# A change to a kernel

A Trainium2 kernel in raw Bass. Each change is traced through the code before it is run; then its result is given, and at the end why.

## The inputs

From the reference program:

~~~python
kernel_name = 'mk_metaformer_d2_conv_nhwc512_r4_b62b75'
~~~

The reference program's inputs, by name, type and shape:

~~~text
x: float32 [2, 16, 64, 128]
L0_conv_pos_bias: float32 [8, 64, 7]
L0_conv_W_qkv: float32 [128, 384]
L0_conv_W_out: float32 [128, 128]
L0_ffn_gate_w: float32 [8, 128]
L0_ffn_gate_b: float32 [8]
L0_ffn_sw1: float32 [2, 512, 128]
L0_ffn_sb1: float32 [2, 512]
L0_ffn_sw2: float32 [2, 128, 512]
L0_ffn_sb2: float32 [2, 128]
L0_ffn_rw1: float32 [8, 512, 128]
L0_ffn_rb1: float32 [8, 512]
L0_ffn_rw2: float32 [8, 128, 512]
L0_ffn_rb2: float32 [8, 128]
L1_conv_mask: float32 [1, 16, 1, 64, 64]
L1_conv_Wq: float32 [128, 128]
L1_conv_bq: float32 [128]
L1_conv_Wk: float32 [128, 128]
L1_conv_bk: float32 [128]
L1_conv_Wv: float32 [128, 128]
L1_conv_bv: float32 [128]
L1_conv_Wp: float32 [128, 128]
L1_conv_bp: float32 [128]
L1_conv_pos_bias: float32 [8, 64, 64]
L1_ffn_gate_w: float32 [8, 128]
L1_ffn_base_w1: float32 [8, 256, 128]
L1_ffn_spline_w1: float32 [8, 256, 128, 8]
L1_ffn_scaler_w1: float32 [8, 256, 128]
L1_ffn_base_w2: float32 [8, 256, 128]
L1_ffn_spline_w2: float32 [8, 256, 128, 8]
L1_ffn_scaler_w2: float32 [8, 256, 128]
L1_ffn_base_w3: float32 [8, 128, 256]
L1_ffn_spline_w3: float32 [8, 128, 256, 8]
L1_ffn_scaler_w3: float32 [8, 128, 256]
~~~

## The kernel

This version passes the check below. Parts that the changes do not touch are left out, as marked.

~~~python
from contextlib import ExitStack
import concourse.bass as bass
import numpy as np
from concourse import mybir
F32 = mybir.dt.float32
U32 = mybir.dt.uint32
F32R = mybir.dt.float32r
I32 = mybir.dt.int32
ACT = mybir.ActivationFunctionType
ALU = mybir.AluOpType
X = mybir.AxisListType.X
P = 128
TOKENS = 2048
TILES = TOKENS // P
GROUP = 4
TURNS = TILES // GROUP
HEADS = 8
DK = 16
PAIRS = HEADS // 2
BLK = 64
# ... lines 21 to 23 left out
EXPERTS = 8
SHARED = 2
FF0 = 512
CH0 = FF0 // P
# ... lines 28 to 39 left out
SLOT_TILES = CHOICES * TOKENS // P + EXPERTS - 1
SPARE = P
PAIRED = CHOICES * TILES
# ... lines 43 to 59 left out
class Count:
    def __init__(self, sem, per_turn, credit=0):
        self.sem, self.per_turn, self.credit = sem, per_turn, credit
    def give_credit(self, eng):
        eng.sem_inc(self.sem, self.credit)
    def wait(self, eng, turn, n):
        eng.wait_ge(self.sem, turn * self.per_turn + (self.credit + n))
class TileCount:
    def __init__(self, sem, times=1, unroll=2, before=2):
        self.sem, self.times, self.unroll = sem, times, unroll
        self.credit = before * times
    def give_credit(self, eng):
        eng.sem_inc(self.sem, self.credit)
    def wait(self, eng, turn, n, part=None):
# ... lines 74 to 76 left out
    def __init__(self, eng, sem, turn=0, per_turn=0, done=0):
        self.eng, self.sem, self.turn, self.per_turn, self.done = eng, sem, turn, per_turn, done
# ... lines 79 to 82 left out
def layer_norm_stats(sb, sem, tag, x_sb, eps, stats=None, arrivals=None):
# ... lines 84 to 90 left out
    def vector(eng):
        if not taken:
            for t in range(TILES):
                if arrivals is not None and t % GROUP == 0:
                    eng.wait_ge(arrivals[t // GROUP], 16)
# ... lines 96 to 110 left out
def attention(nc, sem, tag, x_sb, consts, load, arrived, keys, bias_of, fill, w, eps, next_stats,
              x_stats=None, x_arrivals=None):
    V_BUFFERS = 8
    L_BUFFERS = 3
    ident = consts[:, C_ID:C_ID + P]
    bq, bk, bv, bp = w.get("bq"), w.get("bk"), w.get("bv"), w.get("bp")
    with ExitStack() as own:
        def sb(name, shape, dt=F32):
            return own.enter_context(nc.sbuf_tensor(f"{tag}_{name}", shape, dt))
        def two(name, shape):
            return [sb(f"{name}{i}", shape) for i in range(2)]
        def ps(name, shape):
            return own.enter_context(nc.psum_tensor(f"{tag}_{name}", shape, F32))
# ... lines 124 to 130 left out
        probs = [sb(f"probs{i}", [P, HEADS, keys]) for i in range(L_BUFFERS)]
# ... lines 132 to 139 left out
        ps_S = ps("ps_S", [P, PAIRS, GROUP, P])
        ps_Z = ps("ps_Z", [P, 2, GROUP, P])
# ... lines 142 to 164 left out
        mixed = sem("mixed")
# ... lines 166 to 168 left out
        added = sem("added")
# ... lines 170 to 178 left out
        def after(eng, count, n):
            if n >= 0:
                eng.wait_ge(count, n + 1)
        with nc.Block() as block:
            @block.sync
            def _(eng):
                load(eng)
            @block.tensor
            def _(eng):
# ... lines 188 to 203 left out
                def score(n):
# ... lines 205 to 207 left out
                    for b in range(2):
                        for hp in range(PAIRS):
                            rows = slice(2 * DK * hp, 2 * DK * (hp + 1))
                            mm = eng.matmul(ps_S[:, hp, 0, b * BLK:(b + 1) * BLK],
                                            q_heads[n % 2][rows, b, :, :],
                                            kT[n % 2][rows, b * BLK:(b + 1) * BLK], start=True, stop=True)
                    mm.then_inc(scored, 1)
                @stage
                def turn_probs(n):
                    after(eng, norm_p, n)
                    after(eng, probsT_ok, n - 1)
                    for hp in range(PAIRS):
                        mm = eng.transpose(ps_P[:, hp, :], weights[n % 2][:, 2 * hp:2 * hp + 2, :], ident)
                    mm.then_inc(probs_turned, 1)
                @stage
                def mix(n):
                    after(eng, probsT_ok, n)
                    after(eng, v_ok, n)
                    after(eng, added, n - 1)
                    after(eng, xnT_ok, min(n + MIX - 1, TILES - 1))
                    eng.sem_inc(gate, 1)
                    for hp in range(PAIRS):
                        cols = slice(2 * DK * hp, 2 * DK * (hp + 1))
                        for b in range(2):
                            rows = slice(b * BLK, (b + 1) * BLK)
                            for r in range(2):
                                mm = eng.matmul(ps_Z[cols, b, 0, 0:BLK], v[n % V_BUFFERS][rows, r, cols],
                                                probsT[n % 2][rows, hp, r * BLK:(r + 1) * BLK],
                                                start=(r == 0), stop=(r == 1))
                    mm.then_inc(mixed, 1)
# ... lines 238 to 241 left out
                for i in range(TILES + LAST):
                    score(i - 4)
                    turn_probs(i - 7)
                    mix(i - 1 - MIX)
# ... lines 246 to 249 left out
            def _(eng):
# ... lines 251 to 284 left out
                def copy_v(n):
# ... lines 286 to 288 left out
                    after(eng, mixed, n - V_BUFFERS)
# ... lines 290 to 295 left out
                def exponentials(n):
                    after(eng, shifted, n)
                    e = probs[n % L_BUFFERS][:, :, :]
                    eng.activation(e, e, ACT.Exp).then_inc(exped, 1)
                @stage
                def copy_probs(n):
                    after(eng, probs_turned, n)
                    after(eng, mixed, n - 2)
# ... lines 304 to 316 left out
            def _(eng):
# ... lines 318 to 321 left out
                def subtract_max(n):
                    after(eng, topped, n)
                    after(eng, norm_p, n - L_BUFFERS)
                    eng.tensor_tensor(probs[n % L_BUFFERS][:, :, :], logits[n % L_BUFFERS][:, :, :],
# ... lines 326 to 328 left out
                def normalise(n):
                    after(eng, inv, n)
                    after(eng, probs_turned, n - 2)
                    eng.tensor_tensor(weights[n % 2][:, :, :], probs[n % L_BUFFERS][:, :, 0:BLK],
                                      total[n % L_BUFFERS][:, :].unsqueeze(2).to_broadcast([P, HEADS, BLK]), ALU.mult)\
                       .then_inc(norm_p, 1)
                @stage
                def add_bp(n):
                    after(eng, normed, n)
                    eng.sem_inc(gate, 1)
# ... lines 339 to 345 left out
            def _(eng):
                stats_vector(eng)
                eng.scalar_tensor_tensor(shift[:, :], moments[:, :, 0], -1.0, rstd[:, :], ALU.mult, ALU.mult)\
# ... lines 349 to 352 left out
                if bq is not None:
                    eng.tensor_scalar(q_bias[:, :], half, bq, DK ** -0.5, ALU.mult, ALU.mult)
                eng.tensor_scalar(q_scale[:, :], half, DK ** -0.5, None, ALU.mult).then_inc(ready, 1)
# ... lines 356 to 368 left out
                def row_sums(n):
                    after(eng, exped, n)
                    eng.tensor_reduce(total[n % L_BUFFERS][:, :], probs[n % L_BUFFERS][:, :, :], X, ALU.add)\
# ... lines 372 to 377 left out
                def take_z(n):
                    after(eng, mixed, n)
# ... lines 380 to 386 left out
                def add_out(n):
# ... lines 388 to 390 left out
                    eng.tensor_tensor(x_sb[:, n, :], x_sb[:, n, :], ps_out, ALU.add).then_inc(added, 1)
                @stage
                def measure(n):
                    after(eng, added, n)
                    eng.sem_inc(gate, 1)
# ... lines 396 to 405 left out
class SplineWeights:
# ... lines 407 to 417 left out
    def load(self, eng, e):
        for i in range(self.LOAD_PIECES):
            self.load_piece(eng, e, i)
# ... lines 421 to 439 left out
    def prepare(self, eng, e):
        self.begin(eng, e)
        self.finish(eng, e)
    def prepare_in_pieces(self, eng, e):
        a = e % self.BUFFERS
        first, scal12, last, scal3 = self.views(e)
        eng.wait_ge(self.loaded[a], 16 * self.LOAD_PIECES * (e // self.BUFFERS + 1))
        for c in range(BASES):
            ins = eng.tensor_tensor(first[:, c, :], first[:, c, :], scal12, ALU.mult)
        ins.then_inc(self.scaled[a], 1)
        for k in range(CH1):
            for c in (slice(0, FOLDS), slice(FOLDS, BASES)):
                ins = eng.tensor_tensor(last[:, k, c, :], last[:, k, c, :],
                                        scal3[:, k, :].unsqueeze(1).to_broadcast([P, FOLDS, P]), ALU.mult)
        ins.then_inc(self.scaled[a], 1)
        eng.wait_ge(self.scaled[a], 2 * (e // self.BUFFERS) + 1)
        for c in range(FOLDS):
            ins = eng.tensor_tensor(first[:, c, :], first[:, c, :], first[:, FOLDS + c, :], ALU.subtract)
        ins.then_inc(self.folded[a], 1)
        eng.wait_ge(self.scaled[a], 2 * (e // self.BUFFERS) + 2)
        for k in range(CH1):
            eng.tensor_tensor(last[:, k, 0:FOLDS, :], last[:, k, 0:FOLDS, :], last[:, k, FOLDS:, :],
                              ALU.subtract).then_inc(self.folded[a], 1)
    def begin(self, eng, e):
        a = e % self.BUFFERS
        first, scal12, last, scal3 = self.views(e)
        eng.wait_ge(self.loaded[a], 16 * self.LOAD_PIECES * (e // self.BUFFERS + 1))
        eng.tensor_tensor(first, first, scal12.unsqueeze(1).to_broadcast([P, BASES, 2 * FF1]), ALU.mult)\
           .then_inc(self.scaled[a], 1)
    def finish(self, eng, e):
        a = e % self.BUFFERS
        first, scal12, last, scal3 = self.views(e)
        eng.tensor_tensor(last, last, scal3.unsqueeze(2).to_broadcast([P, CH1, BASES, P]), ALU.mult)\
           .then_inc(self.scaled[a], 1)
        eng.wait_ge(self.scaled[a], 2 * (e // self.BUFFERS) + 1)
        eng.tensor_tensor(first[:, 0:FOLDS, :], first[:, 0:FOLDS, :], first[:, FOLDS:, :], ALU.subtract)\
           .then_inc(self.folded[a], 1)
        eng.wait_ge(self.scaled[a], 2 * (e // self.BUFFERS) + 2)
        for k in range(CH1):
            eng.tensor_tensor(last[:, k, 0:FOLDS, :], last[:, k, 0:FOLDS, :], last[:, k, FOLDS:, :],
                              ALU.subtract).then_inc(self.folded[a], 1)
    def store(self, eng, e):
        for i in range(self.STORE_PIECES):
            self.store_piece(eng, e, i)
# ... lines 484 to 495 left out
def top_two(eng, chain, sb, scores, far, smaller_first, tag):
# ... lines 497 to 503 left out
    for k in range(CHOICES):
        if k == 1:
            chain.after(eng.scalar_tensor_tensor(others[:, :, :], choice[:, 0, :, :], far, scores, ALU.mult, ALU.add))
# ... lines 507 to 509 left out
        chain.after(eng.tensor_tensor(level[:, :, :], level[:, :, :], order, ALU.mult))
# ... lines 511 to 514 left out
def gelu_experts(nc, ctx, x_sb, consts, d, splines, wt, gate, b2, pos1, mask1, s_w, s_small, lane_hot, window_bias,
                 normed_dram, routed_dram, own_sem, to_clear, stats):
    ident = consts[:, C_ID:C_ID + P]
    with ExitStack() as own:
        def sb(name, shape, dt=F32):
            return own.enter_context(nc.sbuf_tensor(f"f0_{name}", shape, dt))
        def ps(name, shape):
            return own.enter_context(nc.psum_tensor(f"f0_{name}", shape, F32))
        sem = own_sem
        ALL = EXPERTS + SHARED
# ... lines 525 to 531 left out
        probs = sb("probs", wide)
        top = sb("top", [P, TILES])
        mix = sb("mix", [P, TILES, ALL])
        mixT = xn[0:ALL, :, :]
        hid = [sb(f"hid{i}", [P, CH0, GROUP * P]) for i in range(2)]
        chosen = sb("chosen", wide)
# ... lines 538 to 545 left out
        before = sb("before", [P, EXPERTS, EXPERTS])
# ... lines 547 to 563 left out
        BACKS = [0, 8, 16, 24, 28, 30, PAIRED]
        slot_h = [sb(f"slot_h{i}", [P, CH0, P]) for i in range(2)]
        slot_y = [sb(f"slot_y{i}", [P, P]) for i in range(Y_BUFFERS)]
        ps_up = [ps(f"ps_up{i}", [P, GROUP * P]) for i in range(3)]
        ps_dn = [ps(f"ps_dn{i}", [P, GROUP, P]) for i in range(3)]
        ps_t = ps("ps_t", [P, GROUP, P])
        ps_lists = ps("ps_lists", [P, GROUP * P])
        ps_g, ps_before, ps_total = (ps_lists[:, i * P:(i + 1) * P].rearrange("p (t e) -> p t e", e=EXPERTS)
                                     for i in range(3))
        ps_slots = ps_lists[:, 3 * P:3 * P + SLOT_TILES + 1]
        turning = [ps_t, ps_dn[0]]
        ps_xT = [ps_t[:, 0, :], ps_lists[:, 0:P]]
# ... lines 576 to 582 stand in the diff
        gated = sem("gated")
        s_shift = sem("s_shift")
        s_exp = sem("s_exp")
        chosen_ok = sem("chosen_ok")
        counted = sem("counted")
        mixed = sem("mixed")
        mixT_mm = sem("mixT_mm")
        mixT_out = sem("mixT_out")
        hot = sem("hot")
        listed = sem("listed")
        lots_ok = sem("lots_ok")
        tokens_ok = sem("tokens_ok")
# ... lines 595 to 600 stand in the diff
        in_up = [sem(f"in_up{i}") for i in range(W_BUFFERS)]
        in_down = [sem(f"in_down{i}") for i in range(W_BUFFERS)]
        in_back = [sem(f"in_back{i}") for i in range(len(BACKS) - 1)]
        out_y = [sem(f"out_y{i}") for i in range(Y_BUFFERS)]
        x_turned = sem("x_turned")
        x_copied = sem("x_copied")
        h_summed = sem("h_summed")
        h_ok = sem("h_ok")
        y_summed = sem("y_summed")
        y_ok = sem("y_ok")
# ... lines 611 to 619 stand in the diff
                for s in to_clear:
                    eng.sem_clear(s)
                eng.wait_ge(normed, TILES)
                eng.dma_start(normed_dram[0:TOKENS, :].rearrange("(t p) c -> p t c", p=P), xn[:, :, :]).then_inc(kept, 16)
                eng.dma_start(normed_dram[TOKENS:, :], xn[:, 0, :]).then_inc(kept, 16)
                lot = {}
                def fetch(n, part, arrived, is_free):
# ... lines 627 to 633 left out
                    with eng.Else():
                        eng.sem_inc(arrived[b], 16)
                def fetch_up(n):
                    if n < SLOT_TILES:
                        lot[n] = eng.value_load(lots[0:1, n:n + 1], min_val=SHARED, max_val=ALL - 1)
# ... lines 639 to 642 left out
                def store(n):
                    if n >= 0:
                        eng.wait_ge(y_ok, n + 1)
                        eng.dma_start(routed_dram[n * P:(n + 1) * P, :], slot_y[n % Y_BUFFERS][:, :])\
# ... lines 647 to 654 stand in the diff
                    fetch_down(n)
                for n in range(SLOT_TILES + 1):
                    fetch_up(n + W_BUFFERS)
# ... lines 658 to 664 stand in the diff
                for g in range(TURNS + 1):
                    if g >= 1:
                        eng.wait_ge(turned_out, g)
                    if g < TURNS:
                        for t in range(GROUP):
                            eng.wait_ge(normed, g * GROUP + t + 1)
                            mm = eng.transpose(turning[g % 2][:, t, :], xn[:, g * GROUP + t, :], ident)
                        mm.then_inc(turned, 1)
                    if g >= 1:
                        for t in range((g - 1) * GROUP, g * GROUP):
                            mm = eng.matmul(ps_g[:, t, :], nT[:, t, :], gate[:, 0:EXPERTS], start=True, stop=True)
                mm.then_inc(gated, 1)
                def go_up(s):
                    a, g = divmod(s, TURNS)
                    eng.wait_ge(s_w[a], 16)
                    for c in range(CH0):
                        i = s * CH0 + c
                        if i >= 3:
                            eng.wait_ge(acted, i + 1 - 3)
                        eng.matmul(ps_up[i % 3][:, :], wt[a][:, c * P:(c + 1) * P],
                                   nT[:, g * GROUP:(g + 1) * GROUP, :], start=True, stop=True).then_inc(up, 1)
                def go_down(s):
                    a, g = divmod(s, TURNS)
                    eng.wait_ge(acted, (s + 1) * CH0)
                    if s >= 3:
                        eng.wait_ge(added, s - 2)
                    if a == 1:
                        eng.wait_ge(mixT_out, g + 1)
                    for t in range(GROUP):
                        for c in range(CH0):
                            mm = eng.matmul(ps_dn[s % 3][:, t, :], hid[s % 2][:, c, t * P:(t + 1) * P],
                                            wt[a][:, FF0 + c * P:FF0 + (c + 1) * P],
                                            start=(c == 0), stop=(c == CH0 - 1 and a == 0))
# ... lines 698 to 703 stand in the diff
                    if g >= 1:
                        eng.wait_ge(mixT_out, g)
                    for t in range(GROUP):
                        mm = eng.transpose(ps_t[0:ALL, t, :], mix[:, g * GROUP + t, :], ident)
                    mm.then_inc(mixT_mm, 1)
                def count():
                    eng.wait_ge(chosen_ok, 1)
                    eng.matmul(ps_before, consts[:, C_UPPER:C_UPPER + P], chosen[:, :, :], start=True, stop=True)
                    eng.matmul(ps_total, consts[:, C_ONES:C_ONES + P], chosen[:, :, :], start=True, stop=True)\
                       .then_inc(counted, 1)
                def list_slots():
                    for i in range(PAIRED):
                        k, t = divmod(i, TILES)
                        eng.wait_ge(hot, i + 1)
# ... lines 718 to 734 stand in the diff
                        if n >= 2:
                            eng.wait_ge(x_copied, n - 1)
                        eng.transpose(ps_xT[n % 2], slot_x[n % X_BUFFERS][:, :], ident).then_inc(x_turned, 1)
                def slot_up(n):
                    if n < SLOT_TILES:
# ... lines 740 to 742 left out
                        if n >= 2:
                            eng.wait_ge(h_ok, n - 1)
                        for c in range(CH0):
                            mm = eng.matmul(ps_h[n % 2][:, c, :], wr[b][:, c * P:(c + 1) * P], slot_xT[n % 2][:, :],
                                            start=True, stop=True)
                        mm.then_inc(h_summed, 1)
                def slot_down(n):
                    if n >= 0:
                        eng.wait_ge(in_down[n % W_BUFFERS], 16 * (n // W_BUFFERS + 1))
                        eng.wait_ge(h_ok, n + 1)
                        if n >= 2:
                            eng.wait_ge(y_ok, n - 1)
                        for c in range(CH0):
                            mm = eng.matmul(ps_y[n % 2], slot_h[n % 2][:, c, :],
# ... lines 757 to 769 stand in the diff
                for g in range(TURNS):
                    eng.wait_ge(turned, g + 1)
                    eng.activation(nT[:, g * GROUP:(g + 1) * GROUP, :], turning[g % 2][:, :, :], ACT.Copy)\
                       .then_inc(turned_out, 1)
                eng.wait_ge(s_shift, 1)
                eng.activation(probs[:, :, :], probs[:, :, :], ACT.Exp).then_inc(s_exp, 1)
                eng.preload_act_table(ACT.Gelu)
                def gelus(s):
                    a = s // TURNS
                    if s >= 2:
                        eng.wait_ge(down, s - 1)
                    for c in range(CH0):
                        i = s * CH0 + c
                        eng.wait_ge(up, i + 1)
                        eng.activation(hid[s % 2][:, c, :], ps_up[i % 3][:, :], ACT.Gelu,
                                       bias=wt[a][:, 2 * FF0 + c:2 * FF0 + c + 1]).then_inc(acted, 1)
                def copy_mix(g):
# ... lines 787 to 801 stand in the diff
                        if n >= 2:
                            eng.wait_ge(h_summed, n - 1)
                        eng.activation(slot_xT[n % 2][:, :], ps_xT[n % 2], ACT.Copy).then_inc(x_copied, 1)
                def slot_gelu(n):
                    if n < SLOT_TILES:
# ... lines 807 to 811 left out
                        for c in range(CH0):
                            ins = eng.activation(slot_h[n % 2][:, c, :], ps_h[n % 2][:, c, :], ACT.Gelu,
                                                 bias=wr[b][:, 2 * FF0 + c:2 * FF0 + c + 1])
                        ins.then_inc(h_ok, 1)
                def copy_y(n):
                    if n >= 0:
# ... lines 818 to 821 left out
                        eng.activation(slot_y[b][:, :], ps_y[n % 2], ACT.Copy).then_inc(y_ok, 1)
                for n in range(2):
                    copy_x(n)
                for n in range(SLOT_TILES + 1):
                    slot_gelu(n)
                    copy_x(n + 2)
                    copy_y(n - 1)
                    if n in STORE:
# ... lines 830 to 835 stand in the diff
                    if n < SLOT_TILES:
                        if n >= X_BUFFERS:
                            eng.wait_ge(h_summed, n - X_BUFFERS + 1)
                        eng.sem_inc(gate_sem, 1)
# ... lines 840 to 842 left out
                def gather_back(m, j):
                    t, k = divmod(m, CHOICES)
                    eng.indirect_dma_start(out=back[m], out_offset=None, in_=routed_dram,
                                           in_offset=bass.IndirectOffsetOnAxis(ap=rows[:, k, t:t + 1], axis=0))\
                       .then_inc(in_back[j], 16)
                eng.wait_ge(kept, 32)
                eng.wait_ge(tokens_ok, 1)
                for n in range(SLOT_TILES):
                    gather(n)
                eng.wait_ge(tokens_ok, 2)
# ... lines 853 to 859 stand in the diff
            def _(eng):
                chain = Chain(eng, s_chain)
                starts = consts[:, C_TILE:C_TILE + SLOT_TILES]
                eng.memset(mix[:, :, 0:SHARED], 1.0)
                eng.memset(goes_on[:, :, 0:1], 0.0)
                eng.memset(goes_on[:, :, 1:], 1.0)
                eng.tensor_scalar(smaller_first[:, :], starts[:, 0:EXPERTS], -1.0, float(EXPERTS * P), ALU.mult, ALU.add)
                stats_vector(eng)
                for t in range(TILES):
                    eng.tensor_scalar(xn[:, t, :], x_sb[:, t, :], moments[:, t, 0:1], rstd[:, t:t + 1],
                                      ALU.subtract, ALU.mult).then_inc(normed, 1)
                splines.prepare(eng, 0)
                eng.wait_ge(gated, 1)
                chain.after(eng.tensor_tensor(probs[:, :, :], ps_g,
                                              gate[:, EXPERTS:].unsqueeze(1).to_broadcast(wide), ALU.add))
# ... lines 875 to 881 stand in the diff
                chain.after(eng.tensor_tensor(probs[:, :, :], probs[:, :, :],
                                              top[:, :].unsqueeze(2).to_broadcast(wide), ALU.mult))
                choice, weight = top_two(eng, chain, sb, probs[:, :, :], -4.0, smaller_first[:, :], "route")
                eng.tensor_tensor(chosen[:, :, :], choice[:, 0, :, :], choice[:, 1, :, :], ALU.add).then_inc(chosen_ok, 1)
                def add_shared(s):
                    eng.wait_ge(down, s + 1)
                    if s >= 1:
                        eng.wait_ge(added, s)
                    g = s % TURNS
# ... lines 891 to 900 stand in the diff
                chain.after(eng.tensor_tensor_scan(upto[:, :, :].rearrange(flat), goes_on[:, :, :].rearrange(flat),
                                                   total[:, :, :].rearrange(flat), 0.0, ALU.mult, ALU.add))
                shape = [P, EXPERTS, TILES]
                chain.after(eng.tensor_tensor(many[:, :, :], upto[:, :, TILES - 1:].to_broadcast(shape),
# ... lines 905 to 907 left out
                chain.after(eng.tensor_tensor(
                    before[:, :, :], tiles_of[:, :].unsqueeze(1).to_broadcast(shape),
                    consts[:, C_EARLIER:C_TILE].rearrange("p (a b) -> p a b", b=EXPERTS), ALU.mult))
                chain.after(eng.tensor_reduce(start[:, :], before[:, :, :], X, ALU.add))
                chain.after(eng.tensor_scalar(start[:, :], start[:, :], float(P), None, ALU.mult))
# ... lines 913 to 919 left out
                chain.after(eng.tensor_tensor(picked[:, :, :, :], choice[:, :, :, :],
                                              base[:, :, :].unsqueeze(1).to_broadcast(pairs), ALU.mult))
# ... lines 922 to 926 left out
                                                     ALU.add, ALU.subtract))
                shape = [P, CHOICES, TILES, SLOT_TILES + 1]
                chain.after(eng.tensor_tensor(in_tile[:, :, :, :], begins[:, :, :].unsqueeze(3).to_broadcast(shape),
                                              consts[:, C_TILE:C_TILE + SLOT_TILES + 1].unsqueeze(1).unsqueeze(1)
# ... lines 931 to 937 stand in the diff
                                      ALU.is_equal).then_inc(hot, 1)
                shape = [P, SLOT_TILES, EXPERTS]
                chain.after(eng.tensor_tensor(begun[:, :, :], start[:, :].unsqueeze(1).to_broadcast(shape),
# ... lines 941 to 970 stand in the diff
                    for m in range(BACKS[j], BACKS[j + 1]):
                        t, k = divmod(m, CHOICES)
                        if k >= 1:
                            eng.wait_ge(measured, m)
                        xt = x_sb[:, t, :]
                        eng.scalar_tensor_tensor(xt, back[m], weight[:, k, t:t + 1], xt, ALU.mult, ALU.add)\
                           .then_inc(measured, 1)
                def measure(j):
                    eng.wait_ge(measured, BACKS[j + 1])
                    for t in range(BACKS[j] // CHOICES, BACKS[j + 1] // CHOICES):
                        ins = eng.bn_stats(stats[:, t, :], x_sb[:, t, :])
                    return ins
                for j in range(len(BACKS) - 1):
# ... lines 984 to 986 left out
def route(sb, sem, x_sb, consts, d, normed_dram, out, tokens, shares, lots, stats, ps_turns, ps_lists, ps_slots,
# ... lines 988 to 999 left out
    chosen = sb("rt_chosen", wide)
# ... lines 1001 to 1006 left out
    before = sb("rt_before", [P, EXPERTS, EXPERTS])
# ... lines 1008 to 1033 left out
    chosen_ok = sem("rt_chosen_ok")
# ... lines 1035 to 1043 left out
    kept = sem("rt_kept")
# ... lines 1045 to 1049 left out
    def sync(eng):
# ... lines 1051 to 1054 left out
        eng.dma_start(normed_dram[0:TOKENS, :].rearrange("(t p) c -> p t c", p=P), xn[:, :, :]).then_inc(kept, 16)
        eng.dma_start(normed_dram[TOKENS:, :], xn[:, 0, :]).then_inc(kept, 16)
    def tensor(eng):
        eng.wait_ge(s_gate, 16)
        for g in range(TURNS + 1):
            if g >= 1:
                eng.wait_ge(turned_out, g)
            if g < TURNS:
                for t in range(GROUP):
                    eng.wait_ge(normed, g * GROUP + t + 1)
                    mm = eng.transpose(ps_turns[g % 2][:, t, :], xn[:, g * GROUP + t, :], ident)
                mm.then_inc(turned, 1)
            if g >= 1:
                for t in range((g - 1) * GROUP, g * GROUP):
                    mm = eng.matmul(ps_g[:, t, :], nT[:, t, :], gate[:, :], start=True, stop=True)
        mm.then_inc(gated, 1)
        eng.wait_ge(chosen_ok, 1)
        eng.matmul(ps_before, consts[:, C_UPPER:C_UPPER + P], chosen[:, :, :], start=True, stop=True)
        eng.matmul(ps_total, consts[:, C_ONES:C_ONES + P], chosen[:, :, :], start=True, stop=True).then_inc(counted, 1)
        eng.wait_ge(entered, 1)
        order = [*range(BY_VECTOR, PAIRED), *range(BY_VECTOR)]
        for i in order:
# ... lines 1077 to 1081 left out
            mm = eng.matmul(ps_slots[:, :], lane_hot[:, i, :], entry[:, k, t, :],
                            start=(i == order[0]), stop=(i == order[-1]))
        mm.then_inc(listed, 1)
    def tensor_shares(eng):
        eng.wait_ge(entered, 2)
        for i in range(PAIRED):
            k, t = divmod(i, TILES)
            mm = eng.matmul(ps_shares[:, :, :], lane_hot[:, i, :], share_entry[:, k, t, :, :],
                            start=(i == 0), stop=(i == PAIRED - 1))
        mm.then_inc(listed, 1)
    def scalar(eng):
        stats_scalar(eng)
        for g in range(TURNS):
            eng.wait_ge(turned, g + 1)
            eng.activation(nT[:, g * GROUP:(g + 1) * GROUP, :], ps_turns[g % 2][:, :, :], ACT.Copy)\
# ... lines 1097 to 1110 left out
    def vector(eng):
# ... lines 1112 to 1115 left out
        eng.tensor_scalar(smaller_first[:, :], starts[:, 0:EXPERTS], -1.0, float(EXPERTS * P), ALU.mult, ALU.add)
        stats_vector(eng)
        for t in range(TILES):
            eng.tensor_scalar(xn[:, t, :], x_sb[:, t, :], moments[:, t, 0:1], rstd[:, t:t + 1],
                              ALU.subtract, ALU.mult).then_inc(normed, 1)
# ... lines 1121 to 1123 left out
        eng.tensor_tensor(chosen[:, :, :], choice[:, 0, :, :], choice[:, 1, :, :], ALU.add).then_inc(chosen_ok, 1)
# ... lines 1125 to 1128 left out
        chain.after(eng.tensor_tensor_scan(upto[:, :, :].rearrange(flat), goes_on[:, :, :].rearrange(flat),
                                           total[:, :, :].rearrange(flat), 0.0, ALU.mult, ALU.add))
# ... lines 1131 to 1135 left out
        chain.after(eng.tensor_tensor(
            before[:, :, :], tiles_of[:, :].unsqueeze(1).to_broadcast(shape),
            consts[:, C_EARLIER:C_TILE].rearrange("p (a b) -> p a b", b=EXPERTS), ALU.mult))
        chain.after(eng.tensor_reduce(start[:, :], before[:, :, :], X, ALU.add))
        chain.after(eng.tensor_scalar(start[:, :], start[:, :], float(P), None, ALU.mult))
# ... lines 1141 to 1147 left out
        chain.after(eng.tensor_tensor(picked[:, :, :, :], choice[:, :, :, :],
                                      base[:, :, :].unsqueeze(1).to_broadcast(pairs), ALU.mult))
# ... lines 1150 to 1161 left out
        eng.tensor_tensor(entry[:, :, :, :], in_tile[:, :, :, :],
                          consts[:, C_TOKEN:C_SPARE].unsqueeze(1).unsqueeze(3).to_broadcast(shape), ALU.mult)\
# ... lines 1164 to 1173 left out
        eng.tensor_scalar(lots[:, :], owner[:, :], -1.0, float(P), ALU.add, ALU.mult).then_inc(lots_ok, 1)
        eng.wait_ge(listed, 1)
        found = ps_slots[:, 0:SLOT_TILES]
        chain.after(eng.tensor_scalar(empty[:, :], found, 0.0, consts[:, C_SPARE:C_END], ALU.is_equal, ALU.mult))
# ... lines 1178 to 1181 left out
        chain.after(eng.tensor_tensor(share[:, 1, :], gap[:, :], share[:, 0, :], ALU.mult))
# ... lines 1183 to 1186 left out
        eng.tensor_tensor(share_entry[:, :, :, 0, :], in_tile[:, :, :, :], high.unsqueeze(3).to_broadcast(shape),
                          ALU.mult)
        eng.tensor_tensor(share_entry[:, :, :, 1, :], in_tile[:, :, :, :],
                          share_rest[:, :, :].unsqueeze(3).to_broadcast(shape), ALU.mult).then_inc(entered, 1)
# ... lines 1191 to 1195 left out
    return (sync, tensor, tensor_shares, scalar, vector, vector_shares, kept, begun_out, lots_ok, tokens_ok, shares_ok)
# ... lines 1197 to 1203 left out
def spline_experts(nc, ctx, x_sb, consts, ident, normed_dram, out, d, splines, slots, lots, stats, cleared):
    with ExitStack() as own:
        def sb(name, shape, dt=F32):
            return own.enter_context(nc.sbuf_tensor(f"kan_{name}", shape, dt))
        def ps(name, shape):
            return own.enter_context(nc.psum_tensor(f"kan_{name}", shape, F32))
        def sem(name):
            return cleared.pop() if cleared else ctx.enter_context(nc.semaphore(f"kan_{name}"))
# ... lines 1212 to 1214 left out
        def count(name, times=1):
            return TileCount(sem(name), times, before=BEFORE)
# ... lines 1217 to 1224 left out
        class Part:
            def __init__(self, tag, n):
                self.u = [sb(f"{tag}u{i}", [P, n]) for i in range(2)]
                self.copied = count(tag + "copied")
# ... lines 1229 to 1233 left out
                self.spread = count(tag + "spread")
                self.dist = count(tag + "dist")
                self.inside = count(tag + "inside")
                self.squared = count(tag + "squared")
                self.cubed = count(tag + "cubed")
                self.summed = count(tag + "summed")
                self.ready = count(tag + "ready")
                self.silu = count(tag + "silu")
                self.used = count(tag + "used")
        px, ph = Part("x", P), Part("h", FF1)
        px.turned = count("xturned")
# ... lines 1245 to 1247 left out
        ps_lists = ps("ps_lists", [P, GROUP * P])
# ... lines 1249 to 1252 left out
        tokens_ok = count("tokens_ok")
        slots_ok = count("slots_ok")
        scattered = TileCount(sem("scattered"), 16, before=0)
        out_y = count("out_y")
        biases_ok = sem("biases_ok")
        gate = sem("gate")
        h1_ok = count("h1_ok")
        y_ok = count("y_ok")
        (route_sync, route_tensor, route_tensor_shares, route_scalar, route_vector, route_vector_shares,
         kept, begun_out, lots_ok, all_tokens_ok, shares_ok) = route(
# ... lines 1263 to 1280 left out
        with nc.Block() as block:
            @block.sync
            def _(eng):
                base = d["experts1"].rearrange("e p r -> (e p) r")
                def fetch_weights(turn, n, prepared, buffer, table, base_buffer, base_table, arrived):
# ... lines 1286 to 1297 left out
                    with eng.Else():
                        eng.sem_inc(arrived.of(n), arrived.each)
                def fetch12(turn, n):
                    if exists(turn, n):
                        px.used.wait(eng, turn, n - 2)
                        eng.sem_inc(gate, 1)
                        at = BASES * 2 * FF1
                        fetch_weights(turn, n, lambda rows: rows, w12[n % 2][:, 0:at], splines.w12_dram,
                                      w12[n % 2][:, at:], lambda rows: rows[:, at:W12], in_12)
                def fetch3(turn, n):
                    if exists(turn, n):
                        ph.used.wait(eng, turn, n - 2)
                        eng.sem_inc(gate, 1)
                        w = w3[n % 2][:, :].rearrange("p (k c) -> p k c", k=CH1)
                        at = BASES * P
                        fetch_weights(turn, n, lambda rows: rows.rearrange("p (k c) -> p k c", k=CH1), w[:, :, 0:at],
                                      splines.w3_dram, w[:, :, at:],
# ... lines 1315 to 1327 left out
            def _(eng):
# ... lines 1329 to 1335 left out
                def layers12(turn, n):
                    if exists(turn, n):
# ... lines 1338 to 1341 left out
                        for m in range(2 * CH1):
                            for c in range(FEAT):
                                rhs = px.f[n % 2][:, c, :] if c < BASES else px.s[n % 2][:, :]
                                at = 2 * c * FF1 + m * P
                                mm = eng.matmul(ps_h[n % 2][:, m, :], w12[n % 2][:, at:at + P], rhs,
                                                start=(c == 0), stop=(c == BASES))
                        mm.then_inc(px.used.sem, 1)
                def layer3(turn, n):
                    if exists(turn, n):
                        in_3.wait(eng, turn, n)
                        y_ok.wait(eng, turn, n - 2)
                        ph.silu.wait(eng, turn, n)
                        ph.ready.wait(eng, turn, n)
                        for i in range(CH1 * FEAT):
# ... lines 1356 to 1358 left out
                            mm = eng.matmul(ps_y[n % 2][:, :], lhs, w3[n % 2][:, i * P:(i + 1) * P],
                                            start=(i == 0), stop=(i == CH1 * FEAT - 1))
                        mm.then_inc(ph.used.sem, 1)
# ... lines 1362 to 1375 left out
            def _(eng):
                for c in (px.copied, px.spread, px.dist, px.squared, px.silu, ph.spread, ph.dist, ph.squared, ph.silu,
                          h1_ok, y_ok):
# ... lines 1379 to 1422 left out
                def store(turn, n):
                    if exists(turn, n):
                        ph.used.wait(eng, turn, n)
                        out_y.wait(eng, turn, n - 2)
                        slots_ok.wait(eng, turn, n)
                        eng.activation(y_sb[n % 2][:, :], ps_y[n % 2][:, :], ACT.Copy, scale=slots_y[n % 2][:, 1:2].bitcast(F32))\
                           .then_inc(y_ok.sem, 1)
# ... lines 1430 to 1436 left out
                def step(turn, n):
# ... lines 1438 to 1442 left out
                    store(turn, n - 2)
# ... lines 1444 to 1451 left out
            def _(eng):
# ... lines 1453 to 1463 left out
                def bases(part, turn, n):
# ... lines 1465 to 1467 left out
                    eng.scalar_tensor_tensor(near, t, 1.0, near, ALU.add, ALU.mult).then_inc(part.cubed.sem, 1)
# ... lines 1469 to 1506 left out
            def _(eng):
                for c in (tokens_ok, slots_ok, out_y):
                    c.give_credit(eng)
                def gather_x(turn, n):
                    if exists(turn, n):
                        px.turned.wait(eng, turn, n - 2)
                        eng.sem_inc(gate, 1)
                        if isinstance(turn, int):
                            at = 2 * turn + n
                            eng.sem_inc(tokens_ok.sem, 1)
                            token = slots[:, 0, at:at + 1]
                        else:
# ... lines 1519 to 1521 left out
                            eng.sem_inc(gate, 1)
# ... lines 1523 to 1529 left out
                def landed_y(turn, n):
                    if exists(turn, n):
                        scattered.wait(eng, turn, n)
                        eng.sem_inc(out_y.sem, 1)
                def scatter_y(turn, n):
                    if exists(turn, n):
                        y_ok.wait(eng, turn, n)
                        slots_ok.wait(eng, turn, n)
                        eng.sem_inc(gate, 1)
# ... lines 1539 to 1541 left out
                eng.wait_ge(kept, 32)
# ... lines 1543 to 1558 left out
def build(nc, d, out, stop=9):
    with ExitStack() as ctx:
        def sb(name, shape, dt=F32):
            return ctx.enter_context(nc.sbuf_tensor(name, shape, dt))
        def sem(name):
            return ctx.enter_context(nc.semaphore(name))
# ... lines 1565 to 1569 left out
        s_x = [sem(f"s_x{g}") for g in range(TURNS)]
# ... lines 1571 to 1587 left out
        with nc.sbuf_tensor("lane_hot", [P, CHOICES, TILES, P], F32R) as lane_hot:
# ... lines 1589 to 1593 left out
        splines = SplineWeights(lambda name, shape: prepared.enter_context(nc.sbuf_tensor(f"sw_{name}", shape, F32)),
                                lambda name: sem(f"sw_{name}"), d, w12_dram, w3_dram)
        with ExitStack() as early:
            def early_sb(name, shape):
                return early.enter_context(nc.sbuf_tensor(name, shape, F32))
# ... lines 1599 to 1603 left out
            s_w = [sem(f"s_wt{i}") for i in range(SHARED)]
# ... lines 1605 to 1662 left out
        spline_experts(nc, ctx, x_sb, consts, ident, normed_dram, out, d, splines, slots, lots, stats, list(gelu_sems))
# ... lines 1664 to 1729 left out
~~~

## The check

Each version is built for the chip and then run in the instruction-level simulator with its race detector on. The run must end, and the outputs must be finite and agree with the reference within bounds. A version can fail by a data race, a semaphore race, a deadlock, NaN or inf, wrong values, a read of memory that it has not written, or a refusal by the build. The simulator fills memory that was never written with NaN and refuses most reads of bytes that still belong to an earlier tile.

## Change 1, to the kernel above

~~~diff
--- before.py
+++ after.py
@@ -576,7 +576,6 @@
         ps_h = [p[:, :].rearrange("p (a b) -> p a b", a=CH0) for p in ps_up[0:2]]
         ps_y = [ps_dn[i][:, 0, :] for i in range(2)]
         STEPS = SHARED * TURNS
-        LISTED = TURNS
         normed = sem("normed")
         turned = sem("turned")
         turned_out = sem("turned_out")
@@ -595,6 +594,7 @@
         up = sem("up")
         acted = sem("acted")
         down = sem("down")
+        halfway = sem("halfway")
         added = sem("added")
         kept = sem("kept")
         in_x = [sem(f"in_x{i}") for i in range(X_BUFFERS)]
@@ -611,9 +611,10 @@
         measured = sem("measured")
         s_chain = sem("chain")
         gate_sem = sem("gate")
-        STORE = {0: (3, 0), 1: (3, 1), 2: (3, 2), 3: (4, 0), 4: (4, 1), 5: (4, 2),
-                 21: (5, 0), 23: (5, 1), 25: (5, 2), 27: (6, 0), 29: (6, 1), 31: (6, 2)}
-        LOAD = {8: (6, 0), 9: (6, 1), 10: (6, 2), 11: (6, 3), 14: (7, 0), 15: (7, 1), 16: (7, 2), 17: (7, 3)}
+        STORE = {6: (1, 0), 8: (1, 1), 10: (1, 2), 12: (2, 0), 14: (2, 1), 16: (2, 2),
+                 27: (3, 0), 29: (3, 1), 31: (3, 2)}
+        LOAD = {15: (4, 0), 17: (4, 1), 18: (4, 2), 19: (4, 3), 21: (5, 0), 23: (5, 1), 25: (5, 2), 26: (5, 3),
+                35: (6, 0), 36: (6, 1), 37: (6, 2), 38: (6, 3)}
         with nc.Block() as block:
             @block.sync
             def _(eng):
@@ -647,8 +648,6 @@
                            .then_inc(out_y[n % Y_BUFFERS], 16)
                 splines.store(eng, 0)
                 splines.load(eng, 3)
-                splines.store(eng, 1)
-                splines.load(eng, 4)
                 eng.wait_ge(lots_ok, 1)
                 for n in range(W_BUFFERS):
                     fetch_up(n)
@@ -658,7 +657,10 @@
                     if n >= 1:
                         fetch_down(n - 1 + W_BUFFERS)
                     store(n - 1)
-                splines.store(eng, 7)
+                splines.store(eng, 4)
+                splines.load(eng, 7)
+                for e in range(5, EXPERTS):
+                    splines.store(eng, e)
             @block.tensor
             def _(eng):
                 eng.wait_ge(s_small, 64)
@@ -698,6 +700,8 @@
                         if a == 1:
                             mm = eng.matmul(ps_dn[s % 3][:, t, :], mixT[:, g * GROUP + t, :], b2[:, :],
                                             start=False, stop=True)
+                            if t == GROUP // 2 - 1:
+                                mm.then_inc(halfway, 1)
                     mm.then_inc(down, 1)
                 def turn_mix(g):
                     eng.wait_ge(mixed, 1)
@@ -718,17 +722,14 @@
                         mm = eng.matmul(ps_slots, lane_hot[:, k, t, :], entry[:, k, t, :],
                                         start=(i == 0), stop=(i == PAIRED - 1))
                     mm.then_inc(listed, 1)
-                for s in range(STEPS + 1):
-                    if s < STEPS:
-                        go_up(s)
-                    if TURNS <= s < STEPS:
-                        turn_mix(s - TURNS)
+                for s in range(TURNS):
+                    go_up(s)
+                    if s == 1:
+                        count()
                     if s >= 1:
                         go_down(s - 1)
-                    if s == 1:
-                        count()
-                    if s == LISTED:
-                        list_slots()
+                list_slots()
+                go_down(TURNS - 1)
                 def turn_x(n):
                     if n < SLOT_TILES:
                         eng.wait_ge(in_x[n % X_BUFFERS], 16 * (n // X_BUFFERS + 1))
@@ -757,13 +758,24 @@
                                             wr[n % W_BUFFERS][:, FF0 + c * P:FF0 + (c + 1) * P],
                                             start=(c == 0), stop=(c == CH0 - 1))
                         mm.then_inc(y_summed, 1)
+                eng.wait_ge(acted, TURNS * CH0)
                 for n in range(2):
                     turn_x(n)
-                eng.wait_ge(added, STEPS)
                 for n in range(SLOT_TILES + 1):
                     slot_up(n)
                     turn_x(n + 2)
+                    if n == 1:
+                        eng.wait_ge(added, TURNS)
                     slot_down(n - 1)
+                eng.wait_ge(h_ok, SLOT_TILES)
+                for s in range(TURNS, STEPS + 1):
+                    if s < STEPS:
+                        go_up(s)
+                        turn_mix(s - TURNS)
+                    if s == TURNS:
+                        eng.wait_ge(y_ok, SLOT_TILES)
+                    else:
+                        go_down(s - 1)
             @block.scalar
             def _(eng):
                 stats_scalar(eng)
@@ -787,15 +799,8 @@
                     eng.wait_ge(mixT_mm, g + 1)
                     eng.activation(mixT[:, g * GROUP:(g + 1) * GROUP, :], ps_t[0:ALL, :, :], ACT.Copy)\
                        .then_inc(mixT_out, 1)
-                for s in range(STEPS):
+                for s in range(TURNS):
                     gelus(s)
-                    if s == TURNS:
-                        eng.wait_ge(kept, 32)
-                    if s >= TURNS:
-                        copy_mix(s - TURNS)
-                    if s == STEPS - 2:
-                        splines.store(eng, 2)
-                splines.load(eng, 5)
                 def copy_x(n):
                     if n < SLOT_TILES:
                         eng.wait_ge(x_turned, n + 1)
@@ -830,6 +835,10 @@
                         splines.store_piece(eng, *STORE[n])
                     if n in LOAD:
                         splines.load_piece(eng, *LOAD[n])
+                eng.wait_ge(kept, 32)
+                for s in range(TURNS, STEPS):
+                    gelus(s)
+                    copy_mix(s - TURNS)
             @block.gpsimd
             def _(eng):
                 def gather(n):
@@ -853,7 +862,23 @@
                 eng.wait_ge(y_summed, SLOT_TILES)
                 for b in range(Y_BUFFERS):
                     eng.wait_ge(out_y[b], 16 * len(range(b, SLOT_TILES, Y_BUFFERS)))
-                for j in range(len(BACKS) - 1):
+                m = 0
+                for s in range(TURNS, STEPS + 1):
+                    if s < STEPS:
+                        for c in (2, 6):
+                            eng.wait_ge(up, s * CH0 + c)
+                            eng.sem_inc(gate_sem, 1)
+                            gather_back(m, m // 8)
+                            m += 1
+                    if s > TURNS:
+                        eng.wait_ge(halfway, s - TURNS)
+                        eng.sem_inc(gate_sem, 1)
+                        gather_back(m, m // 8)
+                        eng.wait_ge(down, s)
+                        eng.sem_inc(gate_sem, 1)
+                        gather_back(m + 1, (m + 1) // 8)
+                        m += 2
+                for j in range(2, len(BACKS) - 1):
                     for m in range(BACKS[j], BACKS[j + 1]):
                         gather_back(m, j)
             @block.vector
@@ -875,7 +900,6 @@
                 chain.after(eng.tensor_reduce(top[:, :], probs[:, :, :], X, ALU.max))
                 eng.tensor_tensor(probs[:, :, :], probs[:, :, :], top[:, :].unsqueeze(2).to_broadcast(wide),
                                   ALU.subtract).then_inc(s_shift, 1)
-                splines.begin(eng, 1)
                 eng.wait_ge(s_exp, 1)
                 chain.after(eng.tensor_reduce(top[:, :], probs[:, :, :], X, ALU.add))
                 chain.after(eng.reciprocal(top[:, :], top[:, :]))
@@ -891,10 +915,6 @@
                     at = slice(g * GROUP, (g + 1) * GROUP)
                     eng.tensor_tensor(x_sb[:, at, :], x_sb[:, at, :], ps_dn[s % 3][:, :, :], ALU.add)\
                        .then_inc(added, 1)
-                eng.wait_ge(chosen_ok, 1)
-                eng.tensor_tensor(mix[:, :, SHARED:], chosen[:, :, :], probs[:, :, :], ALU.mult).then_inc(mixed, 1)
-                splines.finish(eng, 1)
-                add_shared(0)
                 eng.wait_ge(counted, 1)
                 chain.after(eng.tensor_copy(total[:, :, :], ps_total.rearrange("p t e -> p e t")))
                 flat = "p a b -> p (a b)"
@@ -931,7 +951,7 @@
                                               .to_broadcast(shape), ALU.is_equal))
                 chain.after(eng.tensor_tensor(entry[:, :, :, :], in_tile[:, :, :, :],
                                               consts[:, C_TOKEN:C_SPARE].unsqueeze(1).unsqueeze(3).to_broadcast(shape), ALU.mult))
-                add_shared(1)
+                add_shared(0)
                 for i in range(PAIRED):
                     k, t = divmod(i, TILES)
                     eng.tensor_scalar(lane_hot[:, k, t, :], consts[:, C_ROW:C_TOKEN], lane[:, k, t:t + 1], None,
@@ -941,30 +961,30 @@
                                               starts.unsqueeze(2).to_broadcast(shape), ALU.is_le))
                 chain.after(eng.tensor_reduce(owner[:, :], begun[:, :, :], X, ALU.add))
                 eng.tensor_scalar(lots[:, :], owner[:, :], float(SHARED - 1), None, ALU.add).then_inc(lots_ok, 1)
-                add_shared(2)
-                splines.prepare(eng, 2)
                 eng.wait_ge(listed, 1)
                 found = ps_slots[:, 0:SLOT_TILES]
                 chain.after(eng.tensor_scalar(empty[:, :], found, 0.0, consts[:, C_SPARE:C_END], ALU.is_equal, ALU.mult))
                 eng.scalar_tensor_tensor(tokens[:, :], found, -1.0, empty[:, :], ALU.add, ALU.add).then_inc(tokens_ok, 1)
                 eng.tensor_copy(rows[:, :, :], slot[:, :, :]).then_inc(tokens_ok, 1)
-                add_shared(3)
-                add_shared(4)
-                splines.begin(eng, 3)
-                add_shared(5)
-                splines.finish(eng, 3)
+                for s in range(1, TURNS):
+                    add_shared(s)
+                eng.wait_ge(chosen_ok, 1)
+                eng.tensor_tensor(mix[:, :, SHARED:], chosen[:, :, :], probs[:, :, :], ALU.mult).then_inc(mixed, 1)
+                for e in range(1, 4):
+                    splines.prepare_in_pieces(eng, e)
                 shape = [P, PAIRS, 2, BLK]
                 for n in range(WINDOWS // 2):
                     ins = eng.tensor_tensor(window_bias[:, n, :, :].rearrange("p (h b) k -> p h b k", b=2),
                                             pos1[:, :, :].unsqueeze(2).to_broadcast(shape),
                                             mask1[:, 2 * n:2 * n + 2, :].unsqueeze(1).to_broadcast(shape), ALU.add)
                 chain.after(ins)
+                for e in range(4, 7):
+                    splines.prepare_in_pieces(eng, e)
+                add_shared(4)
+                add_shared(5)
+                splines.prepare_in_pieces(eng, 7)
                 add_shared(6)
-                splines.begin(eng, 4)
                 add_shared(7)
-                splines.finish(eng, 4)
-                for e in range(5, EXPERTS):
-                    splines.prepare_in_pieces(eng, e)
                 eng.wait_ge(added, STEPS)
                 def add_routed(j):
                     eng.wait_ge(in_back[j], 16 * (BACKS[j + 1] - BACKS[j]))
~~~

### Trace

1. The diff, hunk by hunk.
 - `LISTED` goes and a new semaphore `halfway` appears. `STORE` and `LOAD` are re-keyed over the slot trips.
 - Sync: `store(1)` and `load(4)` leave the front. After the slots come `store(4)`, `load(7)` and stores 5 to 7.
 - Tensor: `go_down` gives `halfway` at t = 1 when a = 1. Shared steps 0 to 3 run before the slots and 4 to 7 after them. The wait `added >= STEPS` becomes `acted >= 16`, `added >= 4`, `h_ok` and `y_ok`. Banks: `ps_up`, `ps_dn`, `ps_t`, `ps_lists`.
 - Scalar: `gelus` 0 to 3 come before the slots; `gelus` 4 to 7 and `copy_mix` come after.
 - GpSimd: the first sixteen `gather_back` calls are paced by `up`, `halfway` and `down`; the rest start at j = 2.
 - Vector: `splines` and `add_shared` calls move, and `mixed` is given after `add_shared(3)`.

2. Constants. `TILES` = 2048/128 = 16, `TURNS` = 4, `CH0` = 512/128 = 4, `STEPS` = 2·4 = 8. `CHOICES` is not printed, but `top_two` and `EXPERTS` fit 2, which gives `PAIRED` = 32. That matches the fixed entries of `BACKS`, and `SLOT_TILES` = 39.

3. Tensor's first half. Does the new order stall?
 - The order is up 0, up 1, `count`, down 0, up 2, down 1, up 3, down 2, `list_slots`, down 3.
 - `go_up(2)` at i = 11 waits `acted >= 9`, the first gelu of step 2. That gelu needs `down >= 1`, and `go_down(0)` is already issued.
 - `go_up(3)` at i = 15 waits `acted >= 13`, which needs `down >= 2`, given by `go_down(1)`.
 - `list_slots` waits on `hot`. Vector gives it after `add_shared(0)`, which needs only `down >= 1`.
 - `go_down(3)` waits `added >= 1`, given by that same `add_shared(0)`. No cycle forms here.

4. Slot PSUM. Can the slots overwrite a shared result still to be read?
 - `ps_h` lies in `ps_up[0:2]`. `eng.wait_ge(acted, TURNS * CH0)` requires all sixteen gelu reads to be finished.
 - `ps_y` lies in `ps_dn[0]` and `ps_dn[1]`. The first `slot_down` that does anything is `slot_down(0)` at n = 1, and `eng.wait_ge(added, TURNS)` precedes it.
 - `turn_x(1)` writes the `ps_lists` bank, where vector reads `found`. The Trainium skill, on PSUM, makes any two engines on one bank and quadrant a collision, so this matters. The transpose waits for `in_x`, and gpsimd's gather waits `tokens_ok >= 1`, which is attached to the last read of `found`. Ordered.

5. Tensor's second half.
 - `eng.wait_ge(h_ok, SLOT_TILES)` ends the reads of `ps_h` before `go_up(4)`.
 - `turn_mix(0)` writes `ps_t` after the last `copy_x`: scalar's `copy_x` calls precede the last `slot_gelu`, and `h_ok` is that one's completion.
 - `y_ok >= 39` precedes `go_down(4)`, which writes `ps_dn[1]`.
 - Middle trip s = 5: `go_up(5)` at i = 23 waits `acted >= 21`. Scalar reaches that gelu after `copy_mix(0)`, which needs `turn_mix(0)` from s = 4. It also needs `down >= 4`, already met.
 - Last trips: `go_up(7)` needs `down >= 6`, and `go_down(5)` was issued at s = 6. `go_down(7)` waits `added >= 5`, given by `add_shared(4)`. Tensor and scalar can finish.
 - `copy_mix` overwrites `xn` through `mixT`; `eng.wait_ge(kept, 32)` stands before the loop.

6. Spline traffic.
 - `store(0)` followed by `load(3)` fits three buffers. Pieces of expert 1 are stored at n = 6, 8, 10 and expert 4 is loaded at 15 to 19. Expert 2 is stored at 12 to 16 and expert 5 loaded at 21 to 26. Expert 3 is stored at 27 to 31 and expert 6 loaded at 35 to 38. All keys are below 40.
 - Vector reaches `prepare_in_pieces(1)` after `add_shared(3)`, which needs nothing from the slots.
 - Its experts 4 to 6 wait for scalar's loads. Scalar does not need `add_shared(4)` during the slots.
 - Sync loads expert 7 after storing expert 4, and vector's `prepare_in_pieces(7)` waits for it. No cycle shows. The bodies of the piece functions are left out, so their waits are not judged.

7. Mixing weights. `mixed` now comes after `add_shared(3)`, and its reader `turn_mix` waits `mixed >= 1`. `chosen`, `probs` and the memset of `mix` are written earlier in vector's queue; `chosen_ok` is waited for, and `probs` was finished through `chain.after` before `top_two`. Closed.

8. `halfway` and `down` on gpsimd. `mm.then_inc(halfway, 1)` fires on the t = 1 matmul of each a = 1 step, four times in all. Gpsimd waits for 1 to 4 at s = 5 to 8. The `down` waits are 5 to 8, and `down` reaches 8. Both sets can be met.

9. `up` on gpsimd. The question is whether every target of `eng.wait_ge(up, s * CH0 + c)` with `c` in `(2, 6)` is reachable.
 - The increment is one per chunk in `go_up`: `start=True, stop=True).then_inc(up, 1)`, with `for c in range(CH0)`. Each call gives 4.
 - `go_up` runs for s = 0 to 3 in the first loop and, under `if s < STEPS`, for s = 4 to 7 in the second. The total is 8·4 = 32.
 - `slot_up` increments `h_summed`, not `up`.
 - Gpsimd at s = 4 waits 18 and 22; s = 5 waits 22 and 26; s = 6 waits 26 and 30; s = 7 waits 30 and 34.
 - 34 exceeds 32, the final value of `up`. The last wait can never pass.

10. Could an earlier gpsimd target also close a cycle? At s = 4, 22 means the second chunk of `go_up(5)`, which needs nothing from gpsimd at that stage. Gathers proceed, late, up to the wait for 34.

11. Consequence. With s = 4 issuing two gathers and s = 5, 6 and 7 issuing the rest in order, gpsimd stops at s = 7 after its `c = 2` gather. That gather is m = 12, so m = 13 to 15 and all j >= 2 are never issued. `in_back[1]` therefore gets 5·16 = 80 while vector's `add_routed(1)` waits `16 * (16 - 8)` = 128. Vector blocks as well, and the block cannot end.

12. Remaining places. The storage behind `back` is left out. The gathers now overlap shared steps 4 to 7, so an alias with a live buffer there would race; no printed line shows one. The gathers' source rows in `routed_dram` are guarded by the `out_y` waits ahead of the new loop.

13. Weighing. The unreachable wait for 34 is certain on every schedule and needs no timing. The possible alias of `back` is unproven. The forecast is a hang: gpsimd waits for ever at s = 7, c = 6, and vector waits behind it on `in_back[1]`.

Verdict before the run: it deadlocks (chance of passing: 3 in 100).

### Result

The version deadlocked.

~~~text
DeadlockException: Deadlock detected!
simulate(): machine quiescent with 17 timeline(s) still parked — deadlock:
  core 0 I-4956: parked on SemWait { wait: SyncWait { sync_type: semaphore, id: 171, ant_name: Some("f0_up"), wait_mode: sem_ge_imm, wait_value: Some(34), wait_reg: None }, receive_overhead_ns: 8 }
  core 0 I-5395: parked on SemWait { wait: SyncWait { sync_type: semaphore, id: 192, ant_name: Some("f0_in_back1"), wait_mode: sem_ge_imm, wait_value: Some(128), wait_reg: None }, receive_overhead_ns: 7 }
  core 0 I-5459: parked on SemWait { wait: SyncWait { sync_type: semaphore, id: 97, ant_name: Some("barrier_Pool_Activation_PE_DVE_SP_release"), wait_mode: sem_ge_imm, wait_value: Some(1), wait_reg: None }, receive_overhead_ns: 4 }
[cut]
~~~

## Trying a fix

Steps 9 and 11 found this: I-4956 waits for `f0_up` to reach 34, and I-5395 for `f0_in_back1` to reach 128, as computed there. A repair needs both pacing targets inside each shared step's four increments; `c` of 2 and 4 keeps two gathers per step.

~~~diff
--- before.py
+++ after.py
@@ -866,5 +866,5 @@
                 for s in range(TURNS, STEPS + 1):
                     if s < STEPS:
-                        for c in (2, 6):
+                        for c in (2, 4):
                             eng.wait_ge(up, s * CH0 + c)
                             eng.sem_inc(gate_sem, 1)
~~~

The targets become 18, 20, 22, 24, 26, 28, 30 and 32, all within the final 32 of `up`, so sixteen early gathers are issued and both `in_back` counts reach 128. The `halfway` and `down` targets were already reachable. The new risk is that gathers now run beside shared steps 4 to 7 and could race if the left-out storage of `back` overlaps a live buffer. No printed line shows such an overlap, so a pass is likely. Chance of passing: 88 in 100.

The patched version passed the check.

The run confirms that the gathers finish and that no race on `back` is reported; the patched version was not run on a chip. The patch cures the fault and gives up none of the change, since each step keeps its two paced gathers. The first try's "inside each shared step's four increments" asks too much: only the targets at s = 7 must stay within 32. The earlier ones, such as 22 at s = 4, were reachable.

## Why change 1 failed

The rule comes from the code: a `wait_ge` target must not exceed the sum of all increments that can come before it. Here each target on `up`, the largest of which is at s = 7, has to be covered by what `go_up` gives.

Before the change, no printed line of gpsimd waits on `up`. It issued every `gather_back` call in one nested loop after the `out_y` waits, so there was no target on `up` to overshoot. A chip would hang as well, since no other printed line increments `up`; not run.

The trace in hindsight. The forecast was right. Step 9 decided it by comparing the total with the largest target, and step 11 foresaw the wait for 128 that cannot be met. Recounted, step 11 is wrong in its count of gathers: the loop issues two at s = 4, four at s = 5, four at s = 6 and one at s = 7. The last is therefore m = 10, not 12; m = 11 to 15 are never issued there, and `in_back[1]` gets 3·16 = 48, not 80. The conclusion of that step is not affected.

Step 2 rested on inference for `CHOICES`; the targets 34 and 128 do not depend on it. Step 6 left the piece functions' waits unjudged, and step 12 left the storage behind `back` open. The patched version, which differs only in one chunk number, passed the simulator with both in place.

To carry over. When waits are added to pace one engine by another's counter, compute the largest target, usually in the last trip that waits, and compare it with the total of the increments that can come before that wait.
